# A change to a kernel

A Trainium2 kernel in raw Bass for eight cores. Each change is traced through the code before it is run; then its result is given, and at the end why.

## The inputs

From the reference program:

~~~python
kernel_name = 'mk_adj_resnorm_d2_adj_r2_e01957'
_drawn_inputs = setup_inputs
def setup_inputs(seed: int=0):
    np.random.seed(seed)
    _w = jnp.asarray
    def _rec_inputs():
        import jax
        import jax.numpy as jnp
        _gk = jax.random.key(seed)
        x = -0.0002928 + 1 * jax.random.normal(jax.random.fold_in(_gk, 1), (2048, 512), jnp.float32)
        _a = jax.random.bernoulli(jax.random.fold_in(_gk, 2), 0.000976562, (2048, 2048))
        _a = jnp.logical_or(_a, jnp.swapaxes(_a, -1, -2))
        _a = jnp.logical_or(_a, jnp.eye(2048, dtype=bool))
        _af = _a.astype(jnp.float32)
        adj = _af
        return (x, adj)
    x, adj = _rec_inputs()
    def _L0_gnn_setup():
        import jax, jax.numpy as jnp
        import numpy as np
        N = 2048
        D_IN = 512
        H = 16
        DH = D_IN // H
        ALPHA = 0.2
        MASK_VAL = -65500.0
        key = jax.random.key(seed)
        ks = jax.random.split(key, 7)
        x = jax.random.normal(ks[0], (N, D_IN), dtype=jnp.float32)
        adj = jax.random.randint(ks[1], (N, N), 0, 2).astype(jnp.float32)
        s = 1.0 / np.sqrt(D_IN)
        W_seq = jax.random.normal(ks[2], (D_IN, D_IN), dtype=jnp.float32) * s
        a1 = jax.random.normal(ks[3], (DH,), dtype=jnp.float32) / np.sqrt(DH)
        a2 = jax.random.normal(ks[4], (DH,), dtype=jnp.float32) / np.sqrt(DH)
        W_out = jax.random.normal(ks[5], (D_IN, D_IN), dtype=jnp.float32) * s
        b_out = jax.random.normal(ks[6], (D_IN,), dtype=jnp.float32) * 0.01
        return {'x': x, 'adj': adj, 'W_seq': W_seq, 'a1': a1, 'a2': a2, 'W_out': W_out, 'b_out': b_out}
    _L0_gnn_all = _L0_gnn_setup()
    _L0_gnn_in = {k: v for k, v in _L0_gnn_all.items() if k in ('W_seq', 'a1', 'a2', 'W_out', 'b_out')}
    del _L0_gnn_all
    def _L1_gnn_setup():
        import jax, jax.numpy as jnp
        import numpy as np
        N = 4096
        IN_FEATURES = 512
        OUT_FEATURES = 512
        key = jax.random.key(seed)
        k_x, k_adj, k_w, k_b = jax.random.split(key, 4)
        x = jax.random.normal(k_x, (N, IN_FEATURES), dtype=jnp.float32)
        adj = jax.random.uniform(k_adj, (N, N), dtype=jnp.float32)
        stdv = 1.0 / np.sqrt(OUT_FEATURES)
        weight = jax.random.uniform(k_w, (IN_FEATURES, OUT_FEATURES), dtype=jnp.float32, minval=-stdv, maxval=stdv)
        bias = jax.random.uniform(k_b, (OUT_FEATURES,), dtype=jnp.float32, minval=-stdv, maxval=stdv)
        return {'x': x, 'adj': adj, 'weight': weight, 'bias': bias}
    _L1_gnn_all = _L1_gnn_setup()
    _L1_gnn_in = {k: v for k, v in _L1_gnn_all.items() if k in ('weight', 'bias')}
    del _L1_gnn_all
    return {'x': x, 'adj': adj, 'L0_gnn_W_seq': _L0_gnn_in['W_seq'], 'L0_gnn_a1': _L0_gnn_in['a1'], 'L0_gnn_a2': _L0_gnn_in['a2'], 'L0_gnn_W_out': _L0_gnn_in['W_out'], 'L0_gnn_b_out': _L0_gnn_in['b_out'], 'L1_gnn_weight': _L1_gnn_in['weight'], 'L1_gnn_bias': _L1_gnn_in['bias']}
def setup_inputs(seed=0):
    import zlib
    import numpy as np
    out = dict(_drawn_inputs(seed))
    spreads = {}
    factors = {'L0_gnn_b_out': 3.896, 'L1_gnn_bias': 3.878}
    for name, (base, spread) in spreads.items():
        noise = np.random.default_rng([zlib.crc32(name.encode()), seed]).standard_normal(out[name].shape)
        drawn = base * np.exp(spread * noise) if base else spread * noise
        out[name] = jnp.asarray(drawn.astype(out[name].dtype))
    for name, factor in factors.items():
        out[name] = (out[name] * factor).astype(out[name].dtype)
    return out
~~~

## The kernel

This version passes the check below. Parts that the changes do not touch are left out, as marked.

~~~python
import numpy as np
import concourse.bass as bass
from concourse import mybir
from contextlib import ExitStack
P = 128
N = 2048
D = 512
H = 16
DH = D // H
T = N // P
KC = D // P
CORES = 8
OWN = N // CORES
OT = OWN // P
HALVES = 2
OTHER = T - OT
NR = 1024
RT = NR // P
LISTED = NR - OWN
K = 8
LONG_K = K - 1
# ... lines 22 to 28 stand in the diff
RSTD_AT = 4
HELPED = (SETS - 2, SETS - 1)
HELP = 3
AHEAD = 6
# ... lines 33 to 39 stand in the diff
CV = 2 * C
CW = 2 * CV
CH = 4
NCH = T // CH
BANK = 512
TB = BANK // CW
AG = [(0, 6), (6, 11), (11, 16)]
SLOPE = 0.2
STEEP = 2.0 ** 40
UP = 64.0
FP8_ONE = 56
BY_GPSIMD = [f"edges_in{u}" for u in range(ROWS)] + ["al_in"]
# ... lines 52 to 56 left out
fp8, u8, u32, i32 = mybir.dt.float8e4, mybir.dt.uint8, mybir.dt.uint32, mybir.dt.int32
# ... lines 58 to 65 left out
    def sb(self, name, shape, dt):
        return self.ctx.enter_context(self.nc.sbuf_tensor(name, shape, dt))
    def pb(self, name, shape, dt):
        return self.ctx.enter_context(self.nc.psum_tensor(name, shape, dt))
    def sem(self, name):
        if (self.stage, name) not in self.sems:
            taken = self.again.pop() if self.again else self.nc.alloc_semaphore(f"{self.stage}_{name}")
            self.sems[self.stage, name] = taken
        return self.sems[self.stage, name]
# ... lines 75 to 81 left out
        self.idb = r.sb("idb", [P, P], fp16)
        self.w16 = [[r.sb(f"w_{m}{w}", [P, KC, D], fp16) for w in ("h", "l")] for m in ("out", "gcn")]
        self.bias = r.sb("bias", [P, 2, D], fp32)
        self.x1 = r.sb("x1_own", [P, OT, D], fp32)
        self.g16 = [r.sb(f"edge_sums_{w}", [P, KC, OWN], fp16) for w in ("h", "l")]
class Lists:
    def __init__(self, nc, ctx, io):
        r = Room(nc, ctx, "lists", io)
        self.edges = r.sb("edge_nodes", [P, SETS, K], u32)
# ... lines 91 to 97 stand in the diff
        self.from_own = r.sb("from_own", [P, RT, OWN], fp16)
        self.long_row = r.sb("long_row", [P, RT, P], fp16)
        self.s1 = r.sb("s1", [P, SETS, H], fp32)
        self.xr = r.sb("xr", [P, RT, D], fp32)
        self.x_own_in = r.sem("x_own_in")
# ... lines 103 to 122 stand in the diff
        prod = sb("prod", [P, KC, 2, D], fp32)
        junk = prod[:, 0].rearrange("p a n -> p (a n)").bitcast(fp16)
        wp16 = [sb(f"w{w}", [P, KC, WX], fp16) for w in ("h", "l")]
        av = sb("av", [P, 2, DH], fp32)
        wa = sb("wa", [P, KC, 2 * H], fp32)
        al = prod[:, 2:4].rearrange("p k a n -> p (k a n)").rearrange("p (t i) -> p t i", t=RT)
        own16 = sb("own16", [P, OT, N], fp16)
        w2f = (own16[:].rearrange("p t n -> p (t n)").bitcast(fp32).rearrange("p (k n) -> p k n", k=KC), wf[:])
        picks = sb("picks", [P, OTHER, RC], fp8)
# ... lines 132 to 136 left out
        ids = sb("ids", [P, OTHER, 2], fp16)
        before = sb("before", [P, P], fp16)
        one_each = sb("one_each", [P, OTHER], fp32)
        flag = sb("flag", [P, OTHER], fp32)
        flag16 = sb("flag16", [P, OTHER + 1], fp16)
        sofar = sb("sofar", [P, OTHER + 1], fp16)
        far = sb("far", [P, OTHER], fp32)
        rank = sb("rank", [P, OTHER], fp32)
        idx_own = sb("idx_own", [P, RT], u32)
# ... lines 146 to 152 stand in the diff
        long_far = sb("long_far", [P, RT], fp32)
        long_rank = sb("long_rank", [P, RT], fp32)
        long_picks = sb("long_picks", [P, RT, P], fp16)
        long_data = sb("long_data", [P, RT, 2], fp16)
        psq = [pb(f"psq{u}", [P, D], fp32) for u in range(2)]
        psc = [pb(f"psc{u}", [P, 2 * H], fp32) for u in range(2)]
        small = pb("small", [P, BANK], fp32)
        plong = pb("plong", [P, RT, P], fp16)
        counts = small[:, 0:OTHER + 1]
# ... lines 162 to 164 left out
        long_at = small[:, 80:82]
# ... lines 166 to 169 left out
        edges_in = [sem(f"edges_in{u}") for u in range(ROWS)]
# ... lines 171 to 173 left out
        filled = sem("filled")
        consts_ready = sem("consts_ready")
# ... lines 176 to 186 left out
        scored = sem("scored")
        tile_scored = sem("tile_scored")
        tile_in = [sem(f"tile_in{u}") for u in range(STAGED)]
        seen_counted = sem("seen_counted")
        flag_step = sem("flag_step")
        counted = sem("counted")
        picked = sem("picked")
        listing = sem("listing")
        idx_step = sem("idx_step")
# ... lines 196 to 204 stand in the diff
        long_listed = sem("long_listed")
        long_turned = sem("long_turned")
        block = ctx.enter_context(nc.Block())
        @block.sync
        def _(sp):
            def load_x(b):
                if b == 2:
                    sp.wait_ge(x_split, 2)
                sp.dma_start(xs[b], io["x_t"].rearrange("(k p) n -> p k n", p=P)[:, :, b * CB:(b + 1) * CB]
# ... lines 214 to 220 left out
            for t in range(OT):
                sp.dma_start(rows[t], io["adj"][t * P:(t + 1) * P, :]).then_inc(own_edges_in[t], 16)
# ... lines 223 to 227 left out
            for m, name in enumerate(("b_out", "b_gcn")):
# ... lines 229 to 239 left out
                                 ).then_inc(own_al_in, 16)
                sp.wait_ge(tile_staged, t + 1)
                sp.wait_ge(tile_scored, t + 1)
                sp.dma_start(table[:, t, :], staged[t % STAGED]).then_inc(tile_in[t % STAGED], 16)
            for u in range(STAGED):
                sp.wait_ge(tile_in[u], 16 * len(range(u, T, STAGED)))
            sp.wait_ge(bias_loaded, 32)
        @block.gpsimd
        def _(pool):
# ... lines 249 to 257 stand in the diff
                           allow_small_or_imprecise_dtypes=True).then_inc(consts_ready, 1)
            nc.gpsimd.iota(ranks[:], pattern=[[1, RC]], base=0, channel_multiplier=0,
                           allow_small_or_imprecise_dtypes=True).then_inc(consts_ready, 1)
# ... lines 261 to 267 stand in the diff
            pool.wait_ge(a_loaded, 32)
            pool.wait_ge(w_loaded, 16)
            for k in range(KC):
                for a in range(2):
# ... lines 272 to 308 stand in the diff
                nc.gpsimd.indirect_dma_start(lists.xr[:, t, :], None, io["x_rows"],
                                             bass.IndirectOffsetOnAxis(ap=idx[:, t:t + 1], axis=0)
                                             ).then_inc(lists.x_listed_in, 16)
        @block.scalar
        def _(act):
            def x_cut(b):
                act.wait_ge(x_loaded[b], 16)
                if b >= 2:
                    act.wait_ge(projected, BLOCK * (b - 1))
                    act.wait_ge(scored, BLOCK * (b - 1))
                for c in np.split(np.arange(CB), 2 if b == 0 else 1):
                    at = slice(c[0], c[-1] + 1)
                    nc.scalar.activation(xp[0][:, :, b % 2, at], xs[b][:, :, at], ACT.Copy).then_inc(x_high, 1)
# ... lines 322 to 334 left out
            def count(t):
                if t < OT:
                    act.wait_ge(own_edges_in[t], 16)
                else:
                    act.wait_ge(edges_in[t % ROWS], 16 * ((t - OT) // ROWS + 1))
# ... lines 340 to 342 left out
                nc.scalar.activation(own16[:, t] if t < OT else junk, rows[t % ROWS], ACT.Copy,
# ... lines 344 to 387 left out
        def _(dve):
            def x_low(b):
                for j, c in enumerate(np.split(np.arange(CB), 2 if b == 0 else 1)):
                    at = slice(c[0], c[-1] + 1)
                    dve.wait_ge(x_high, b + 2 if b else j + 1)
                    nc.vector.tensor_tensor(xp[1][:, :, b % 2, at], xs[b][:, :, at], xp[0][:, :, b % 2, at],
                                            ALU.subtract).then_inc(x_split, 1)
            def w2_low(m):
                dve.wait_ge(w2_high[m], 1)
                nc.vector.scalar_tensor_tensor(kept.w16[m][1][:], w2f[m], UP, kept.w16[m][0][:], ALU.mult, ALU.subtract)
            def wa_sum(k):
# ... lines 399 to 429 stand in the diff
            nc.vector.tensor_scalar(far[:], flag[:], -NEVER, NEVER, ALU.mult, ALU.add).then_inc(flag_step, 1)
            dve.wait_ge(counted, 1)
            dve.wait_ge(flag_step, 4)
            nc.vector.tensor_tensor(rank[:], counts[:, 0:OTHER], far[:], ALU.add).then_inc(flag_step, 1)
            nc.vector.tensor_scalar(lists.verdict[:, 0:1], counts[:, OTHER:OTHER + 1], float(LISTED), None, ALU.is_gt)
            dve.wait_ge(consts_ready, 3)
            dve.wait_ge(flag_step, 5)
            for t in range(OTHER):
                nc.vector.tensor_scalar(picks[:, t, :], ranks[:], rank[:, t:t + 1], None, ALU.is_equal,
# ... lines 439 to 442 left out
            nc.vector.tensor_copy(idx[:, OT:RT], listed_at[:, :, 0]).then_inc(idx_ready, 1)
            nc.vector.tensor_scalar(pad[:, OT:RT], listed_at[:, :, 1], -float(N), float(N), ALU.mult,
                                    ALU.add).then_inc(idx_step, 1)
            nc.vector.tensor_scalar(lists.idx_s1[:, OT:RT], listed_at[:, :, 0], float(TABLE // H), None, ALU.mult)
            nc.vector.tensor_copy(listed[:, OT:RT], listed_at[:, :, 1]).then_inc(idx_step, 1)
            nc.vector.tensor_copy(long_data[:, OT:RT, 0], listed_at[:, :, 0]).then_inc(idx_step, 1)
            dve.wait_ge(idx_step, 1)
            nc.vector.tensor_tensor(idx_own[:, OT:RT], listed_at[:, :, 0], pad[:, OT:RT], ALU.add).then_inc(idx_ready, 1)
            for k in range(1, KC):
                wa_sum(k)
            dve.wait_ge(wa_high, 1)
# ... lines 454 to 477 stand in the diff
                                           ALU.mult).then_inc(long_step, 1)
            dve.wait_ge(long_step, 2)
            nc.vector.tensor_copy(long16[:, 0:RT], is_long[:]).then_inc(long_step, 1)
            nc.vector.tensor_tensor_scan(long_sofar[:, 1:RT + 1], one_each[:, 0:RT], is_long[:], 0.0, ALU.mult,
                                         ALU.add).then_inc(long_step, 1)
            nc.vector.tensor_scalar(long_far[:], is_long[:], -NEVER, NEVER, ALU.mult, ALU.add).then_inc(long_step, 1)
            dve.wait_ge(long_counted, 1)
            dve.wait_ge(long_step, 5)
            nc.vector.tensor_tensor(long_rank[:], long_counts[:, 0:RT], long_far[:], ALU.add).then_inc(long_step, 1)
            nc.vector.tensor_scalar(lists.verdict[:, 1:2], long_counts[:, RT:RT + 1], float(P), None, ALU.is_gt)
            dve.wait_ge(long_step, 6)
            for t in range(RT):
                nc.vector.tensor_scalar(long_picks[:, t, :], ranks[:, 0:P], long_rank[:, t:t + 1], None,
                                        ALU.is_equal).then_inc(long_picked, 1)
# ... lines 492 to 498 stand in the diff
            def x_tile(x, k, t):
                return xp[x][:, k, t // BLOCK % 2, t % BLOCK * P:(t % BLOCK + 1) * P]
            def project(t):
                pe.wait_ge(x_split, t // BLOCK + 2 if t >= BLOCK // 2 else 1)
                if t >= 2:
                    pe.wait_ge(tile_staged, t - 1)
                for k in range(KC):
                    for m, (x, w) in enumerate(PARTS):
# ... lines 507 to 509 left out
            def score(t):
                if t >= 2:
                    pe.wait_ge(tile_scored, t - 1)
                for k in range(KC):
                    for m, (x, w) in enumerate(PARTS):
# ... lines 515 to 517 left out
            def count_long():
                pe.wait_ge(long_step, 5)
                nc.tensor.matmul(long_counts, before[:], long16[:], start=True, stop=False)
                nc.tensor.matmul(long_counts, lists.ones16[:], long_sofar[:], start=False, stop=True).then_inc(long_counted, 1)
            def list_long():
                pe.wait_ge(long_picked, RT)
                for t in range(RT):
                    last = nc.tensor.matmul(long_at, long_picks[:, t, :], long_data[:, t, :], start=(t == 0),
                                            stop=(t == RT - 1))
                last.then_inc(long_listed, 1)
                for t in range(RT):
                    last = nc.tensor.transpose(plong[:, t, :], long_picks[:, t, :], kept.idb[:])
# ... lines 530 to 536 stand in the diff
                    last = nc.tensor.matmul(seen[:, j:j + 1], own16[:, t, OWN + j * P:OWN + (j + 1) * P],
                                            lists.ones16[:, 0:1], start=(t == 0), stop=(t == OT - 1))
            last.then_inc(seen_counted, 1)
            pe.wait_ge(consts_ready, 5)
            pe.wait_ge(flag_step, 3)
            nc.tensor.matmul(counts, before[:], flag16[:], start=True, stop=False)
            nc.tensor.matmul(counts, lists.ones16[:], sofar[:], start=False, stop=True).then_inc(counted, 1)
            for t in range(1, BLOCK):
                project(t)
# ... lines 546 to 559 left out
                score(t)
            for t in range(2 * BLOCK, T):
                project(t)
                score(t)
            count_long()
            list_long()
def attend_lists(nc, kept, lists, io):
    with ExitStack() as ctx:
        r = Room(nc, ctx, "lists", io)
# ... lines 569 to 576 stand in the diff
        es = sb("es", [P, 2, K, H], fp32)
        el = sb("el", [P, 2, K, H], fp32)
        ed = sb("ed", [P, 2, K, H], fp32)
        ew = sb("ew", [P, 2, K, H], fp32)
        den = sb("den", [P, SETS, H], fp32)
        den16 = sb("den16", [P, 2, H], fp16)
        long_den = sb("long_den", [P, RT, H], fp32)
        part = sb("part", [P, 2, D], fp16)
        rec = sb("rec", [P, 2, 2, H], fp32)
# ... lines 586 to 599 left out
        gmx = sb("gmx", [2 * H, 1], fp32)
        grow = sb("grow", [1, 2 * H], fp32)
        x1r = sb("x1r", [P, 2, D], fp32)
        xp = sb("xp", [P, 2, 2, D], fp16)
        pacc = [pb(f"pacc{u}", [P, D], fp32) for u in range(4)]
        ph = pb("ph", [P, 2, KC, P], fp16)
        pm = pb("pm", [P, D], fp32)
        pg = [pb(f"pg{u}", [P, 2, OWN], fp32) for u in range(2)]
# ... lines 608 to 616 stand in the diff
        max_turned = sem("max_turned")
        max_row = sem("max_row")
        max_spread = sem("max_spread")
        bounded = sem("bounded")
        longer_counted = sem("longer_counted")
        judged = sem("judged")
        s1_in = [sem(f"s1_in{u}") for u in range(BUFFERS)]
        nodes_in = [sem(f"nodes_in{u}") for u in range(BUFFERS)]
        guarded = sem("guarded")
# ... lines 626 to 663 left out
        def edges_of(n):
            return LONG_K if ORDER[n] == LONG else K
# ... lines 666 to 671 left out
        def mixed_in(n):
            if n == FIRST_MIXED:
                return [t for t in range(RT) if ORDER.index(t) < n]
            return [t for t in range(RT) if ORDER.index(t) == n - 1 >= FIRST_MIXED]
# ... lines 676 to 681 left out
        def _(pool):
            def fetch(n):
                for k in range(edges_of(n)):
                    nc.gpsimd.indirect_dma_start(
                        nodes[:, n % BUFFERS, k, :], None, io["table"],
                        bass.IndirectOffsetOnAxis(ap=lists.edges[:, ORDER[n], k:k + 1], axis=0)
                    ).then_inc(nodes_in[n % BUFFERS], 16)
            def fetch_scores(n):
                if ORDER[n] >= OT:
                    nc.gpsimd.indirect_dma_start(
# ... lines 692 to 694 left out
            def rstd(t):
# ... lines 696 to 699 left out
                nc.gpsimd.tensor_tensor(ve[:, u], mv[:, u, 1:2], consts[:, 0:1], ALU.add).then_inc(rstd_step, 1)
# ... lines 701 to 705 left out
            def weigh_last(n):
                pool.wait_ge(e_ready, n + 1)
                first, at = by_dve(n), (2 * HELP - 1) * HELPED.index(n)
                for k in range(first, K):
                    v = nodes[:, n % BUFFERS, k, 2 * H:TABLE].rearrange("p (h d) -> p h d", h=H)
                    nc.gpsimd.tensor_tensor(v, v, spread(el[:, n % 2, k, :][:, :, None], [P, H, DH]),
                                            ALU.mult).then_inc(last_weighed, 1)
                for j, k in enumerate(range(first + 1, K)):
                    pool.wait_ge(last_weighed, at + HELP + j)
                    total = nodes[:, n % BUFFERS, first, 2 * H:TABLE]
                    nc.gpsimd.tensor_tensor(total, total, nodes[:, n % BUFFERS, k, 2 * H:TABLE],
                                            ALU.add).then_inc(last_weighed, 1)
# ... lines 718 to 724 stand in the diff
                for t in mixed_in(n - RSTD_AT):
                    rstd(t)
                if n < SETS:
                    if n >= BUFFERS:
                        pool.wait_ge(set_summed, n - BUFFERS + 1)
                    fetch_scores(n)
                    if ORDER[n] == LONG:
                        pool.wait_ge(long_found, 1)
                    fetch(n)
# ... lines 734 to 736 left out
        def _(act):
# ... lines 738 to 769 left out
            for n in SLOTS:
                if n - 1 == ORDER.index(LONG):
                    act.wait_ge(den_ready, n)
                    nc.scalar.activation(den16[:, 0], den[:, LONG], ACT.Copy).then_inc(part_high, 1)
# ... lines 774 to 799 left out
        def _(dve):
            def edge_scores(n):
# ... lines 802 to 804 left out
                nc.vector.tensor_tensor(top_s[:, s], s1[:, s], kept.G[:, H:2 * H], ALU.add).then_inc(top_ready, 1)
# ... lines 806 to 808 left out
                nc.vector.tensor_tensor(es[:, u, 0:c], nodes[:, n % BUFFERS, 0:c, H:2 * H],
                                        spread(s1[:, s:s + 1, :], [P, c, H]), ALU.add).then_inc(e_sum, 1)
# ... lines 811 to 824 left out
            def edge_weights(n):
                s, u, c = ORDER[n], n % 2, edges_of(n)
                dve.wait_ge(e_exp, n + 1)
                nc.vector.tensor_tensor(el[:, u, 0:c], ew[:, u, 0:c], spread(lists.is_edge[:, s, 0:c][:, :, None], [P, c, H]),
                                        ALU.mult).then_inc(e_ready, 1)
            def edge_sum(n):
                dve.wait_ge(e_ready, n + 1)
                nc.vector.tensor_reduce(den[:, ORDER[n]], el[:, n % 2, 0:edges_of(n)].rearrange("p k h -> p h k"), AX.X,
                                        ALU.add).then_inc(den_ready, 1)
# ... lines 834 to 839 left out
            def den_sum(t):
# ... lines 841 to 844 left out
                nc.vector.tensor_tensor(rec[:, t % 2, 0], den[:, t], long_den[:, t], ALU.add).then_inc(rec_step, 1)
# ... lines 846 to 848 left out
            def normalise(t):
# ... lines 850 to 852 left out
                nc.vector.tensor_tensor(ht[:, u].rearrange("p (h d) -> p h d", h=H),
                                        bank(ORDER.index(t))[:].rearrange("p (h d) -> p h d", h=H),
# ... lines 855 to 858 left out
            def biased(t):
                dve.wait_ge(mixed, t + 1)
                nc.vector.scalar_tensor_tensor(y[:, t % 2], pm[:], 1.0 / UP, kept.bias[:, 0, :], ALU.mult,
                                               ALU.add).then_inc(y_ready, 1)
            def elu(t):
                u = t % 2
                dve.wait_ge(y_exp, t + 1)
                nc.vector.scalar_tensor_tensor(ye[:, u], y[:, u], 0.0, ye[:, u], ALU.max, ALU.add).then_inc(y_elu, 1)
            def add_x(t):
# ... lines 868 to 875 left out
                nc.vector.scalar_tensor_tensor(z[:, u], ye[:, u], -1.0, lists.xr[:, t, :], ALU.add,
                                               ALU.add).then_inc(z_ready, 1)
# ... lines 878 to 880 left out
            def variance(t):
                dve.wait_ge(stats_ready, t + 1)
                nc.vector.bn_aggr(mv[:, t % 2], st[:, t % 2]).then_inc(var_ready, 1)
            def x_last(t):
                if t == RT - 1:
                    dve.wait_ge(rstd_ready, t + 1)
                    nc.vector.tensor_scalar(x1(t), z[:, t % 2], mv[:, t % 2, 0:1], rs[:, t % 2], ALU.subtract,
                                            ALU.mult).then_inc(x1_ready, 1)
            def x_low(t):
# ... lines 890 to 906 stand in the diff
                dve.wait_ge(max_turned, 1)
                nc.vector.tensor_reduce(gmx[:], pmax[0:2 * H, 0:P], AX.X, ALU.max).then_inc(row_max, 1)
                dve.wait_ge(max_turned, 2)
                nc.vector.tensor_copy(grow[:], pmax[0:1, 0:2 * H]).then_inc(max_row, 1)
                dve.wait_ge(max_spread, 1)
                nc.vector.tensor_copy(kept.G[:], pmax[:, 0:2 * H]).then_inc(bounded, 1)
            def judge():
                dve.wait_ge(longer_counted, 1)
                nc.vector.tensor_copy(lists.verdict[:, 2:3], longer_at).then_inc(judged, 1)
                dve.wait_ge(judged, 1)
                nc.vector.tensor_reduce(kept.dense[:], lists.verdict[:], AX.X, ALU.max)
            def part_low(n):
                dve.wait_ge(part_high, 1)
                nc.vector.tensor_tensor(den16[:, 1], den[:, LONG], den16[:, 0], ALU.subtract).then_inc(part_split, 1)
# ... lines 921 to 936 left out
            for n in SLOTS:
# ... lines 938 to 960 left out
                if n - 1 == ORDER.index(LONG):
# ... lines 962 to 991 left out
        def _(pe):
            def sum_edges(n, ks):
                last = None
                for k in ks:
                    if k < by_dve(n):
                        pe.wait_ge(weighed, weighed_before(n) + k + 1)
                    else:
                        pe.wait_ge(last_weighed, (2 * HELP - 1) * (HELPED.index(n) + 1))
                    if k == 0 and n >= 4:
                        if ORDER[n - 4] == LONG:
# ... lines 1002 to 1004 left out
                    last = nc.tensor.matmul(bank(n)[:], kept.idf[:], nodes[:, n % BUFFERS, k, 2 * H:TABLE], start=(k == 0),
                                            stop=(ORDER[n] == LONG and k == LONG_K - 1))
                return last
            def add_long(t):
                for w in range(2):
                    last = nc.tensor.matmul(bank(ORDER.index(t))[:], lists.long_row[:, t, :], part[:, w], start=False,
# ... lines 1011 to 1020 left out
            def mix(t):
# ... lines 1022 to 1024 left out
                for k in range(KC):
                    for m, (x, w) in enumerate(PARTS):
# ... lines 1027 to 1046 left out
            pe.wait_ge(long_found, 2)
            nc.tensor.matmul(longer_at, lists.ones16[:], longer[:], start=True, stop=True).then_inc(longer_counted, 1)
            for n in SLOTS:
                now = mixed_in(n)
                ks = [] if n >= SETS else range(edges_of(n) if n not in HELPED else by_dve(n) + 1)
                if n - 1 == ORDER.index(LONG):
# ... lines 1053 to 1080 left out
                if ks:
                    sum_edges(n, ks[-3:]).then_inc(set_summed, 1)
                    if n > ORDER.index(LONG):
# ... lines 1084 to 1105 left out
def dense_values(nc, kept, ways, io):
    with ExitStack() as ctx:
        r = Room(nc, ctx, "dense_values", io)
        sb, pb, sem = r.sb, r.pb, r.sem
        V, S2, sc = ways.V, ways.S2, kept.sc
        xs = V[:].rearrange("p t h c -> p (t h c)")[:, 0:2 * KC * N].bitcast(fp32).rearrange("p (k n) -> p k n", k=KC)
        xp = [sb(f"dx{w}", [P, KC, N], fp16) for w in ("h", "l")]
# ... lines 1113 to 1117 left out
        s1r = sb("s1r", [H, N], fp32)
# ... lines 1119 to 1137 left out
        def _(sp):
            sp.dma_start(wf[:], io["w_seq"].rearrange("(k p) n -> p k n", p=P)).then_inc(w_loaded, 16)
            for k in range(KC):
                sp.dma_start(xs[:, k, :], io["x_t"][k * P:(k + 1) * P, :]).then_inc(x_loaded[k], 16)
# ... lines 1142 to 1145 left out
        def _(act):
# ... lines 1147 to 1151 left out
            for k in range(KC):
                act.wait_ge(x_loaded[k], 16)
                nc.scalar.activation(xp[0][:, k], xs[:, k], ACT.Copy).then_inc(x_high, 1)
# ... lines 1155 to 1159 left out
        def _(dve):
# ... lines 1161 to 1169 left out
            for k in range(KC):
                dve.wait_ge(x_high, k + 1)
                nc.vector.tensor_tensor(xp[1][:, k], xs[:, k], xp[0][:, k], ALU.subtract).then_inc(x_split, 1)
# ... lines 1173 to 1191 left out
        def _(pe):
# ... lines 1193 to 1198 left out
            for t in range(T):
                if t >= 2:
                    pe.wait_ge(scaled, 2 * t - 2)
                for k in range(KC):
                    for m, (x, w) in enumerate(PARTS):
# ... lines 1204 to 1206 left out
def dense_rows(nc, kept, ways, io, half):
    with ExitStack() as ctx:
        r = Room(nc, ctx, "dense_rows", io)
        sb, pb, sem = r.sb, r.pb, r.sem
        AB, adjT = ways.AB, ways.adjT
        at = sb(f"at{half}", [P, 2, N], fp32)
        ab = sb(f"ab{half}", [P, 2, N], fp16)
# ... lines 1214 to 1218 left out
        edges_in = [sem(f"edges_in{u}") for u in range(2)]
# ... lines 1220 to 1228 left out
        def _(sp):
# ... lines 1230 to 1234 left out
            for t in range(RT):
# ... lines 1236 to 1238 left out
                sp.dma_start(at[:, t % 2], io["adj"][n:n + P, :]).then_inc(edges_in[t % 2], 16)
            sp.wait_ge(heads_in, 32)
        @block.gpsimd
        def _(pool):
            pool.wait_ge(al_in, 16)
            nc.gpsimd.tensor_copy(ways.al[:], alf[:])
            for t in range(RT):
                pool.wait_ge(edges_in[t % 2], 16 * (t // 2) + 16)
# ... lines 1247 to 1250 left out
        def _(act):
            act.wait_ge(row_step, 4)
            nc.scalar.activation(ea[:], ea[:], ACT.Exp).then_inc(row_exp, 1)
            for t in range(RT):
                for f in range(2):
                    act.wait_ge(edges_turned, 2 * t + f + 1)
                    nc.scalar.activation(adjT[:, t, f * (T // 2):(f + 1) * (T // 2), :], pat[f][:], ACT.Copy,
                                         scale=float(FP8_ONE)).then_inc(edges_out, 1)
        @block.vector
        def _(dve):
            nc.vector.tensor_tensor(t1[:], kept.sc[:, half * RT:(half + 1) * RT, 0, :],
                                    spread(kept.G[:, None, H:2 * H], [P, RT, H]), ALU.add).then_inc(row_step, 1)
# ... lines 1263 to 1295 left out
def dense_attend(nc, ways, io, half):
    with ExitStack() as ctx:
        r = Room(nc, ctx, "dense_attend", io)
        sb, pb, sem = r.sb, r.pb, r.sem
# ... lines 1300 to 1320 left out
        def join(eng, ops, h):
            a = h % 2
            eng.wait_ge(head_out, 2 * h + 2)
            ops.tensor_tensor(pair[:].rearrange("p t s c -> p t (s c)"), esum[a][:, :, 0:CV],
                              esum[a][:, :, CV:CW], ALU.add).then_inc(joined, 1)
# ... lines 1326 to 1328 left out
            for s in range(2):
                eng.wait_ge(pair_step, 3 * h + s + 1)
                ops.tensor_tensor(hid[:, :, h, :], hid[:, :, h, :], pair[:, :, s, :], ALU.add).then_inc(pair_step, 1)
# ... lines 1332 to 1364 left out
        def _(dve):
# ... lines 1366 to 1370 left out
            for h in range(H):
# ... lines 1372 to 1377 left out
                def sign(c):
                    for j in range(CH * c, CH * c + CH // 2):
                        ins = nc.vector.tensor_scalar(edge[a][:, j, :], s1b[a][:], S2[:, h, 0, j:j + 1],
                                                      float(FP8_ONE), ALU.is_gt, ALU.mult)
                    ins.then_inc(dve_sign, 1)
                sign(0)
                for c in range(NCH):
# ... lines 1385 to 1388 left out
                    e = edge[a][:, CH * c:CH * (c + 1), :].rearrange("p j (t i) -> p j t i", t=RT).bitcast(u32)
                    m = adjT[:, :, CH * c:CH * (c + 1), :].rearrange("p t j i -> p j t i").bitcast(u32)
# ... lines 1391 to 1430 left out
        def _(pool):
            def join_plain(it):
                pool.wait_ge(plain_out, 3 * it + 3)
                nc.gpsimd.tensor_tensor(plain[:], asum[:, :, 0:C], asum[:, :, C:CV], ALU.add).then_inc(plain_joined, 1)
# ... lines 1435 to 1448 left out
def dense_finish(nc, kept, ways, io, half):
    with ExitStack() as ctx:
        r = Room(nc, ctx, "dense_finish", io)
        sb, pb, sem = r.sb, r.pb, r.sem
# ... lines 1453 to 1489 left out
        def _(pool):
# ... lines 1491 to 1495 left out
            def rstd(t):
                u = t % 2
                pool.wait_ge(var_ready, t + 1)
                nc.gpsimd.tensor_tensor(ve[:, u], mv[:, u, 1:2], consts[:, 0:1], ALU.add).then_inc(eps_added, 1)
# ... lines 1500 to 1551 left out
        def _(dve):
# ... lines 1553 to 1555 left out
            def biased(t):
                dve.wait_ge(mixed, t + 1)
                nc.vector.scalar_tensor_tensor(y[:, t % 2], pm[t % 2][:], 1.0 / UP, kept.bias[:, 0, :], ALU.mult,
                                               ALU.add).then_inc(y_ready, 1)
            def elu(t):
                u = t % 2
                dve.wait_ge(y_exp, t + 1)
                nc.vector.scalar_tensor_tensor(ye[:, u], y[:, u], 0.0, ye[:, u], ALU.max, ALU.add).then_inc(y_elu, 1)
                dve.wait_ge(y_elu, t + 1)
                dve.wait_ge(x_in[t], 16)
                nc.vector.scalar_tensor_tensor(z[:, u], ye[:, u], -1.0, xr[:, t, :], ALU.add, ALU.add).then_inc(z_ready, 1)
# ... lines 1567 to 1588 left out
            for k in range(KC):
                if half == 0:
                    nc.vector.tensor_copy(ways.sums[:, k], pg[k][:])
                else:
                    nc.vector.tensor_tensor(ways.sums[:, k], ways.sums[:, k], pg[k][:], ALU.add).then_inc(sums_out, 1)
# ... lines 1594 to 1598 left out
        def _(pe):
# ... lines 1600 to 1607 left out
            def mix(t):
# ... lines 1609 to 1611 left out
                for k in range(KC):
                    for m, (x, w) in enumerate(PARTS):
# ... lines 1614 to 1629 left out
def write_own(nc, kept, io):
    with ExitStack() as ctx:
        r = Room(nc, ctx, "write", io)
        sb, pb, sem = r.sb, r.pb, r.sem
# ... lines 1634 to 1655 left out
        def _(pool):
            nc.gpsimd.memset(consts[:, 0:1], EPS).then_inc(consts_set, 1)
            nc.gpsimd.memset(consts[:, 1:2], -0.5).then_inc(consts_set, 1)
            for t in range(OT):
                nc.gpsimd.tensor_tensor(xb[:, t], kept.x1[:, t], kept.bias[:, 1, :], ALU.add).then_inc(xb_ready, 1)
            pool.wait_ge(consts_set, 2)
            for t in range(OT):
                pool.wait_ge(var_ready, t + 1)
                nc.gpsimd.tensor_tensor(ve[:, t], mv[:, t, 1:2], consts[:, 0:1], ALU.add).then_inc(eps_added, 1)
# ... lines 1665 to 1667 left out
        def _(dve):
            for t in range(OT):
                dve.wait_ge(mixed, t + 1)
                dve.wait_ge(xb_ready, t + 1)
                nc.vector.scalar_tensor_tensor(z[:, t], po[t][:], 1.0 / UP, xb[:, t], ALU.mult, ALU.add).then_inc(z_ready, 1)
# ... lines 1673 to 1681 left out
        def _(pe):
            for t in range(OT):
                for k in range(KC):
                    for m, (x, w) in enumerate(PARTS):
# ... lines 1686 to 1688 left out
INPUTS = {"x_t": [D, N], "x_rows": [N, D], "adj": [N, N], "own_cols": [N + P, OWN], "w_seq": [D, D], "a1": [DH],
          "a2": [DH], "w_out": [D, D], "b_out": [D], "w_gcn": [D, D], "b_gcn": [D]}
def build_program():
    nc = bass.Bass("TRN2", target_bir_lowering=False)
    io = {name: nc.dram_tensor(name, shape, fp32, kind="ExternalInput").ap() for name, shape in INPUTS.items()}
    io["out"] = nc.dram_tensor("out", [OWN, D], fp32, kind="ExternalOutput").ap()
    io["table"] = nc.dram_tensor("table", [N, TABLE], fp32, kind="Internal").ap()
    io["s1_rows"] = nc.dram_tensor("s1_rows", [H, N], fp32, kind="Internal").ap()
# ... lines 1697 to 1710 left out
def kernel(x, adj, L0_gnn_W_seq, L0_gnn_a1, L0_gnn_a2, L0_gnn_W_out, L0_gnn_b_out, L1_gnn_weight, L1_gnn_bias):
    from concourse.bass_utils import run_bass_kernel_spmd
    x, adj = np.asarray(x), np.asarray(adj)
# ... lines 1714 to 1717 left out
    for c in range(CORES):
        x_c = np.roll(x, -OWN * c, axis=0)
        adj_c = np.roll(adj, (-OWN * c, -OWN * c), axis=(0, 1))
        own_cols = np.concatenate([adj_c[0:OWN].T, np.zeros((P, OWN), adj.dtype)])
        in_maps.append({"x_t": np.ascontiguousarray(x_c.T), "x_rows": np.ascontiguousarray(x_c),
                        "adj": np.ascontiguousarray(adj_c), "own_cols": np.ascontiguousarray(own_cols), **shared})
    res = run_bass_kernel_spmd(build_program(), in_maps, core_ids=list(range(CORES)))
    return np.concatenate([res.results[c]["out"] for c in range(CORES)], axis=0)
~~~

## The check

Each version is built for the chip and then run in the instruction-level simulator with its race detector on. The run must end, and the outputs must be finite and agree with the reference within bounds. A version can fail by a data race, a semaphore race, a deadlock, NaN or inf, wrong values, a read of memory that it has not written, or a refusal by the build. The simulator fills memory that was never written with NaN and refuses most reads of bytes that still belong to an earlier tile. The race detector takes semaphore waits and drains, with what follows from them, as order. Queue order serves between TensorE's matmuls and transposes, except in the row-tile case below; on another engine it does not order a compute instruction's write after an earlier compute instruction's read, whatever the distance. It also counts as data races, when nothing orders them, two engines on one PSUM bank and 32-partition quadrant, reads included; two matmuls from different row tiles of one tiling mode into one bank and quadrant; and two Pool instructions in which different Q7 cores both read or both write the same 16 partitions, the cores being counted from each operand's start partition. A wait on an engine's compute instruction covers its earlier compute instructions. Most reads of SBUF or PSUM bytes last written under another tensor's name are refused, padding included.

## Change 1, to the kernel above

~~~diff
--- before.py
+++ after.py
@@ -22,7 +22,7 @@
 LONG = RT
 SETS = RT + 1
 BUFFERS = 4
-CODED = [0, 1, 4, 7]
+ROW = N + K
 ORDER = [0, LONG] + list(range(1, RT))
 FIRST_MIXED = 2
 LATE_WEIGHTS = FIRST_MIXED + 1
@@ -33,7 +33,8 @@
 TABLE = D + 2 * H
 BLOCK = 4
 STAGED = 8
-ROWS = 3
+ROWS = 4
+LONG_ROW = 2
 CB = BLOCK * P
 NB = N // CB
 C = DH + 1
@@ -91,7 +92,8 @@
         self.is_edge = r.sb("is_edge", [P, SETS, K], fp32)
         self.idx = r.sb("idx", [P, SETS], u32)
         self.idx_s1 = r.sb("idx_s1", [P, SETS], u32)
-        self.long_least = r.sb("long_least", [P, 1], fp32)
+        self.long_last = r.sb("long_last", [P, 1], fp32)
+        self.eight_ones = r.sb("eight_ones", [P, K], fp32)
         self.verdict = r.sb("verdict", [P, 3], fp32)
         self.ones_row = r.sb("ones_row", [1, P], fp32)
         self.ones16 = r.sb("ones16", [P, P], fp16)
@@ -103,20 +105,23 @@
         self.x_listed_in = r.sem("x_listed_in")
         self.long_edges_in = r.sem("long_edges_in")
         features, held = KC * 2 * CB, BUFFERS * K * TABLE
-        room = r.sb("room", [P, max(held, features + (ROWS + 3) * N)], fp32)
+        room = r.sb("room", [P, max(held, features + (ROWS + 1) * ROW + N)], fp32)
         self.nodes = room[:, 0:held].rearrange("p (u k c) -> p u k c", u=BUFFERS, k=K)
         xs = room[:, 0:features].rearrange("p (u k n) -> p u k n", k=KC, u=2)
         self.xs = [xs[:, 0], xs[:, 1], xs[:, 0], self.xr[:, OT:OT + KC]]
-        edges = room[:, features:features + (ROWS + 3) * N].rearrange("p (u n) -> p u n", n=N)
-        self.rows = [edges[:, u] for u in range(ROWS)]
-        self.node1 = edges[:, ROWS]
-        self.code = [edges[:, ROWS + 1 + u] for u in range(2)]
+        edges = room[:, features:features + (ROWS + 1) * ROW].rearrange("p (u n) -> p u n", n=ROW)
+        self.rows = [edges[:, u, 0:N] for u in range(ROWS)]
+        self.rows_ended = [edges[:, u] for u in range(ROWS)]
+        self.row_ends = edges[:, :, N:ROW]
+        self.rest = edges[:, ROWS, 0:N]
+        self.rest_ended = edges[:, ROWS]
+        self.node = room[:, features + (ROWS + 1) * ROW:features + (ROWS + 1) * ROW + N]
 def prepare(nc, kept, lists, io):
     with ExitStack() as ctx:
         r = Room(nc, ctx, "prepare", io)
         sb, pb, sem = r.sb, r.pb, r.sem
         sc = kept.sc
-        xs, rows, code, node1, idx = lists.xs, lists.rows, lists.code, lists.node1, lists.idx
+        xs, rows, idx = lists.xs, lists.rows, lists.idx
         RC = (RT - OT) * P
         xp = [sb(f"x{w}", [P, KC, 2, CB], fp16) for w in ("h", "l")]
         wf = sb("wf", [P, KC, D], fp32)
@@ -146,7 +151,7 @@
         pad = sb("pad", [P, RT], fp32)
         listed = sb("listed", [P, RT], fp32)
         degree = sb("degree", [P, RT], fp32)
-        top = sb("top", [P, RT, K], fp32)
+        found = sb("found", [P, RT, K], u32)
         is_long = sb("is_long", [P, RT], fp32)
         long16 = sb("long16", [P, RT + 1], fp16)
         long_sofar = sb("long_sofar", [P, RT + 1], fp16)
@@ -196,9 +201,7 @@
         idx_ready = sem("idx_ready")
         al_in = sem("al_in")
         degreed = sem("degreed")
-        coded_by_dve = sem("coded_by_dve")
-        coded = sem("coded")
-        topped = sem("topped")
+        searched = sem("searched")
         long_step = sem("long_step")
         long_counted = sem("long_counted")
         long_picked = sem("long_picked")
@@ -249,9 +252,11 @@
             for m in (before, ids, kept.idf, kept.idb, lists.ones16, lists.ones_row, one_each):
                 nc.gpsimd.memset(m[:], 1.0).then_inc(filled, 1)
             nc.gpsimd.memset(listed[:, 0:OT], 1.0).then_inc(filled, 1)
+            nc.gpsimd.memset(lists.row_ends, 1.0).then_inc(filled, 1)
+            nc.gpsimd.memset(lists.eight_ones[:], 1.0).then_inc(filled, 1)
             for m in (flag16[:, OTHER:OTHER + 1], sofar[:, 0:1], long16[:, RT:RT + 1], long_sofar[:, 0:1]):
                 nc.gpsimd.memset(m, 0.0).then_inc(filled, 1)
-            pool.wait_ge(filled, 12)
+            pool.wait_ge(filled, 14)
             nc.gpsimd.affine_select(out=before[:], in_=before[:], compare_op=ALU.is_gt, fill=0.0, base=0,
                                     pattern=[[1, P]], channel_multiplier=-1).then_inc(consts_ready, 1)
             nc.gpsimd.iota(ids[:, :, 0], pattern=[[P, OTHER]], base=OWN, channel_multiplier=1,
@@ -261,7 +266,7 @@
             for m in (kept.idf, kept.idb):
                 nc.gpsimd.affine_select(out=m[:], in_=m[:], compare_op=ALU.is_equal, fill=0.0, base=0,
                                         pattern=[[-1, P]], channel_multiplier=1).then_inc(consts_ready, 1)
-            nc.gpsimd.iota(node1, pattern=[[1, N]], base=1, channel_multiplier=0,
+            nc.gpsimd.iota(lists.node, pattern=[[1, N]], base=0, channel_multiplier=0,
                            allow_small_or_imprecise_dtypes=True).then_inc(consts_ready, 1)
             nc.gpsimd.iota(long_data[:, 0:OT, 0], pattern=[[P, OT]], base=0, channel_multiplier=1,
                            allow_small_or_imprecise_dtypes=True).then_inc(consts_ready, 1)
@@ -272,37 +277,22 @@
                     nc.gpsimd.tensor_tensor(prod[:, k, a].rearrange("p (h d) -> p h d", h=H),
                                             wf[:, k].rearrange("p (h d) -> p h d", h=H),
                                             spread(av[:, a:a + 1, :], [P, H, DH]), ALU.mult).then_inc(multiplied, 1)
-            others = [t for t in range(RT) if t not in CODED]
             def fetch_edges(t):
                 if t >= ROWS:
                     pool.wait_ge(degreed, t - ROWS + 1)
-                    if t - ROWS in CODED:
-                        pool.wait_ge(coded_by_dve, CODED.index(t - ROWS) + 1)
-                    else:
-                        pool.wait_ge(coded, others.index(t - ROWS) + 1)
+                    pool.wait_ge(searched, t - ROWS + 1)
                 nc.gpsimd.indirect_dma_start(rows[t % ROWS], None, io["adj"],
                                              bass.IndirectOffsetOnAxis(ap=idx[:, t:t + 1], axis=0)
                                              ).then_inc(edges_in[t % ROWS], 16)
-            def encode(t):
-                pool.wait_ge(edges_in[t % ROWS], 16 * ((t - OT) // ROWS + 1))
-                pool.wait_ge(topped, t - 1)
-                pool.wait_ge(consts_ready, 6)
-                nc.gpsimd.tensor_tensor(code[t % 2], rows[t % ROWS], node1, ALU.mult).then_inc(coded, 1)
             def fetch_columns(t):
                 nc.gpsimd.indirect_dma_start(al[:, t, :], None, io["own_cols"],
                                              bass.IndirectOffsetOnAxis(ap=idx_own[:, t:t + 1], axis=0)
                                              ).then_inc(al_in, 16)
             pool.wait_ge(idx_ready, 2)
-            for t in range(OT, OT + ROWS):
+            for t in range(OT, RT):
                 fetch_edges(t)
             pool.wait_ge(wa_step, KC)
-            for t in range(OT, OT + ROWS):
-                fetch_columns(t)
-            for j, t in enumerate(others):
-                encode(t)
-                if OT + ROWS + j < RT:
-                    fetch_edges(OT + ROWS + j)
-            for t in range(OT + ROWS, RT):
+            for t in range(OT, RT):
                 fetch_columns(t)
             pool.wait_ge(x_split, NB + 1)
             for t in range(OT, RT):
@@ -399,31 +389,24 @@
                 dve.wait_ge(multiplied, 2 * k + 2)
                 nc.vector.tensor_reduce(wa[:, k], prod[:, k].rearrange("p a (h d) -> p (a h) d", h=H), AX.X,
                                         ALU.add).then_inc(wa_step, 1)
-            def encode(t):
+            def search(t):
                 if t < OT:
                     dve.wait_ge(own_edges_in[t], 16)
                 else:
                     dve.wait_ge(edges_in[t % ROWS], 16 * ((t - OT) // ROWS + 1))
-                    dve.wait_ge(topped, t - 1)
-                nc.vector.tensor_tensor(code[t % 2], rows[t % ROWS], node1, ALU.mult).then_inc(coded_by_dve, 1)
-            def highest(t):
-                if t in CODED:
-                    dve.wait_ge(coded_by_dve, CODED.index(t) + 1)
-                else:
-                    dve.wait_ge(coded, len([m for m in range(t + 1) if m not in CODED]))
-                nc.vector.max(top[:, t, :], code[t % 2]).then_inc(topped, 1)
+                nc.vector.max_index(found[:, t, :], lists.eight_ones[:], lists.rows_ended[t % ROWS]).then_inc(searched, 1)
             for k in range(0, KC, 2):
                 dve.wait_ge(w_high, k // 2 + 1)
                 nc.vector.scalar_tensor_tensor(wp16[1][:, k:k + 2, 0:D], wf[:, k:k + 2], UP, wp16[0][:, k:k + 2, 0:D],
                                                ALU.mult, ALU.subtract).then_inc(w_split, 1)
             x_low(0)
-            dve.wait_ge(consts_ready, 6)
+            dve.wait_ge(filled, 14)
             for t in range(OT):
-                encode(t)
+                search(t)
             dve.wait_ge(seen_counted, 1)
             nc.vector.tensor_scalar(flag[:], seen, 0.0, None, ALU.is_gt).then_inc(flag_step, 1)
             dve.wait_ge(flag_step, 1)
-            dve.wait_ge(filled, 12)
+            dve.wait_ge(filled, 14)
             nc.vector.tensor_copy(flag16[:, 0:OTHER], flag[:]).then_inc(flag_step, 1)
             nc.vector.tensor_tensor_scan(sofar[:, 1:OTHER + 1], one_each[:], flag[:], 0.0, ALU.mult,
                                          ALU.add).then_inc(flag_step, 1)
@@ -454,24 +437,21 @@
             dve.wait_ge(wa_step, KC)
             nc.vector.scalar_tensor_tensor(wp16[1][:, :, D:WX], wa[:], UP, wp16[0][:, :, D:WX], ALU.mult,
                                            ALU.subtract).then_inc(wa_split, 1)
-            highest(0)
-            highest(1)
             w2_low(1)
             x_low(2)
-            highest(2)
-            encode(4)
-            highest(3)
-            highest(4)
+            search(2)
+            search(3)
             x_low(3)
-            highest(5)
+            search(4)
+            search(5)
             w2_low(0)
-            encode(7)
-            highest(6)
-            highest(7)
-            dve.wait_ge(topped, RT)
-            nc.vector.tensor_scalar(lists.is_edge[:, 0:RT], top[:], 0.0, None, ALU.is_gt)
-            nc.vector.tensor_scalar(lists.edges[:, 0:RT], top[:], -1.0, 0.0, ALU.add, ALU.max)
-            nc.vector.tensor_copy(long_data[:, :, 1], top[:, :, K - 1]).then_inc(long_step, 1)
+            search(6)
+            search(7)
+            dve.wait_ge(searched, RT)
+            nc.vector.tensor_scalar(lists.is_edge[:, 0:RT], found[:], float(N), None, ALU.is_lt)
+            nc.vector.scalar_tensor_tensor(lists.edges[:, 0:RT], found[:], float(N), found[:], ALU.is_lt, ALU.mult)
+            nc.vector.tensor_scalar(long_data[:, :, 1], found[:, :, K - 1], -1.0, float(N), ALU.mult,
+                                    ALU.add).then_inc(long_step, 1)
             dve.wait_ge(degreed, RT)
             dve.wait_ge(idx_step, 3)
             nc.vector.scalar_tensor_tensor(is_long[:], degree[:], float(K), listed[:], ALU.is_gt,
@@ -492,7 +472,7 @@
             dve.wait_ge(long_listed, 1)
             nc.vector.tensor_copy(idx[:, LONG:LONG + 1], long_at[:, 0:1])
             nc.vector.tensor_scalar(lists.idx_s1[:, LONG:LONG + 1], long_at[:, 0:1], float(TABLE // H), None, ALU.mult)
-            nc.vector.tensor_copy(lists.long_least[:], long_at[:, 1:2])
+            nc.vector.tensor_scalar(lists.long_last[:], long_at[:, 1:2], -1.0, float(N), ALU.mult, ALU.add)
             nc.vector.tensor_copy(lists.s1[:, 0:OT], sc[:, 0:OT, 0, :])
         @block.tensor
         def _(pe):
@@ -530,7 +510,7 @@
                 last.then_inc(long_turned, 1)
             pe.wait_ge(w_split, KC // 2)
             project(0)
-            pe.wait_ge(filled, 12)
+            pe.wait_ge(filled, 14)
             pe.wait_ge(degreed, OT)
             for j in range(OTHER):
                 for t in range(OT):
@@ -569,8 +549,7 @@
         sb, pb, sem = r.sb, r.pb, r.sem
         nodes, s1, idx = lists.nodes, lists.s1, lists.idx
         wh, wl = kept.w16[0]
-        node1, code = lists.node1, lists.code
-        top2 = sb("top2", [P, K], fp32)
+        found2 = sb("found2", [P, K], u32)
         longer = sb("longer", [P, 1], fp16)
         guard = sb("guard", [P, SETS, H], fp32)
         top_s = sb("top_s", [P, SETS, H], fp32)
@@ -608,9 +587,8 @@
         pden = pm[:, 0:RT * H].rearrange("p (t h) -> p t h", t=RT)
         longer_at = pm[:, RT * H:RT * H + 1]
         pmax = pm[:, RT * H + P:RT * H + 2 * P]
-        numbered = sem("numbered")
-        long_coded = sem("long_coded")
-        long_topped = sem("long_topped")
+        long_masked = sem("long_masked")
+        long_searched = sem("long_searched")
         long_found = sem("long_found")
         node_max = sem("node_max")
         row_max = sem("row_max")
@@ -718,7 +696,7 @@
             for c, value in enumerate((EPS, -0.5, -1.0)):
                 nc.gpsimd.memset(consts[:, c:c + 1], value).then_inc(consts_set, 1)
             pool.wait_ge(consts_set, 3)
-            nc.gpsimd.indirect_dma_start(lists.rows[LONG % ROWS], None, io["adj"],
+            nc.gpsimd.indirect_dma_start(lists.rows[LONG_ROW], None, io["adj"],
                                          bass.IndirectOffsetOnAxis(ap=idx[:, LONG:LONG + 1], axis=0)
                                          ).then_inc(lists.long_edges_in, 16)
             for n in range(SETS + RSTD_AT + 1):
@@ -890,17 +868,16 @@
                 dve.wait_ge(x1_ready, 2 * t + 2)
                 nc.vector.tensor_tensor(xp[:, t % 2, 1], x1(t), xp[:, t % 2, 0], ALU.subtract).then_inc(x_split, 1)
             def find_long():
-                nc.vector.scalar_tensor_tensor(code[0], node1, lists.long_least[:], node1, ALU.is_lt,
-                                               ALU.mult).then_inc(numbered, 1)
-                dve.wait_ge(numbered, 1)
                 dve.wait_ge(lists.long_edges_in, 16)
-                nc.vector.tensor_tensor(code[1], lists.rows[LONG % ROWS], code[0], ALU.mult).then_inc(long_coded, 1)
-                dve.wait_ge(long_coded, 1)
-                nc.vector.max(top2[:], code[1]).then_inc(long_topped, 1)
-                dve.wait_ge(long_topped, 1)
-                nc.vector.tensor_scalar(lists.edges[:, LONG], top2[:], -1.0, 0.0, ALU.add, ALU.max).then_inc(long_found, 1)
-                nc.vector.tensor_scalar(lists.is_edge[:, LONG], top2[:], 0.0, None, ALU.is_gt)
-                nc.vector.tensor_scalar(longer[:], top2[:, LONG_K:K], 0.0, None, ALU.is_gt).then_inc(long_found, 1)
+                nc.vector.scalar_tensor_tensor(lists.rest, lists.node, lists.long_last[:], lists.rows[LONG_ROW],
+                                               ALU.is_gt, ALU.mult).then_inc(long_masked, 1)
+                dve.wait_ge(long_masked, 1)
+                nc.vector.max_index(found2[:], lists.eight_ones[:], lists.rest_ended).then_inc(long_searched, 1)
+                dve.wait_ge(long_searched, 1)
+                nc.vector.scalar_tensor_tensor(lists.edges[:, LONG], found2[:], float(N), found2[:], ALU.is_lt,
+                                               ALU.mult).then_inc(long_found, 1)
+                nc.vector.tensor_scalar(lists.is_edge[:, LONG], found2[:], float(N), None, ALU.is_lt)
+                nc.vector.tensor_scalar(longer[:], found2[:, LONG_K:K], float(N), None, ALU.is_lt).then_inc(long_found, 1)
             def bound_scores():
                 nc.vector.tensor_reduce(smax[:], kept.sc[:].rearrange("p t s h -> p (s h) t"), AX.X,
                                         ALU.max).then_inc(node_max, 1)
~~~

### Trace

1. The hunks, in order.
   - `CODED` goes and `ROW = N + K` = 2056 comes. `ROWS` 3→4, with `LONG_ROW = 2`.
   - `Lists`: `long_least` becomes `long_last`; `eight_ones` [P, 8] fp32 is new.
   - `room` is carved anew: `rows`, `rows_ended`, `row_ends`, `rest`, `rest_ended`, `node`.
   - `prepare`: `top` becomes `found` (u32). Semaphores `coded_by_dve`, `coded`, `topped` become `searched`.
   - Pool: two more memsets, `filled` target 14, a zero-based iota, no `encode`, and all edge fetches before all column fetches.
   - DVE: `search(t)` uses `max_index`; the tail computes `is_edge`, `edges`, `long_data` and `long_last` from indices. The tensor wait becomes 14.
   - `attend_lists`: `top2` becomes `found2`, `find_long` is rewritten, and the long row lands in `rows[LONG_ROW]`.

2. Room layout. `features` = 4·2·512 = 4096 and `held` = 4·8·544 = 17408. Row slots start at 4096, 6152, 8208, 10264; `rest` is 12320..14368 with ends to 14376; `node` is 14376..16424. The size stays max(17408, 16424) = 17408, as before (the old sum was 16384). All views share the name `room`, so the other-name rule is not met. `eight_ones` adds 32 bytes and the rest are swaps of equal size; growth is small.

3. Do the attend-stage node buffers overwrite what `find_long` needs? Each buffer holds 4352 words. `fetch(0)` writes 0..4352 and misses `rows[2]`, `rest` and `node`. Before `fetch(1)` Pool executes `pool.wait_ge(long_found, 1)`. That increment follows the DVE's wait on `long_searched`, so the mask and the search have ended. Buffers 2 and 3, which cover `rest` and `node`, are fetched later in Pool's program. The ends of `rest` at 14368 lie in buffer 3, untouched until n=3. Closed by the `long_found` wait.

4. Who writes the new bytes before the first read? `row_ends` is memset over all five slots, the fifth for `rest_ended`. `eight_ones` is memset as well. The `filled` count is 7+1+1+1+4 = 14. DVE waits `filled` 14 before `search(0)`. Edge DMAs and the `rest` write cover only 0:N, so the ends survive. `rest` 0:N is written by `scalar_tensor_tensor` before its search, with `long_masked` between them. No unwritten byte is read.

5. Four row slots by hand. t=2 and t=3 go to rows 2 and 3 without a wait, since own tiles use rows 0 and 1. t=4 goes to row 0 after `degreed` 1 and `searched` 1; t=5 to row 1 after 2 and 2; t=6 to row 2 after 3 and 3; t=7 to row 3 after 4 and 4. Read waits: t=2..5 want 16 on semaphores 2, 3, 0, 1; t=6 and t=7 want 16·(4//4+1) = 32, likewise 16·(5//4+1) = 32. The second DMA on a semaphore is issued only after the first was waited on through `searched`. Both readers, ACT's count and DVE's search, are waited for. No race or mixed count remains.

6. Can Pool and DVE wait on each other? Pool blocks at t=6 for `searched` 3, which is `search(2)`. Before it DVE needs `idx_ready` work, `multiplied` and `x_low(2)`. The multiplications precede the fetches in Pool's program. `search(2)` and `search(3)` need only edges 2 and 3, already issued. t=7 needs `searched` 4, also before `x_low(3)`. `search(6)` and `search(7)` follow. DVE and Pool therefore form no cycle.

7. What of ACT? `x_low(2)` needs ACT's `x_cut(2)`. If ACT ran `count(6)` or `count(7)` before it, `search(2)` would never come. ACT's call order is left out. Formerly t=7 came after `encode(5)`, which needed `topped` 4, behind `x_low(2)`; so `count(7)` was already behind `x_cut(2)`. For t=6 the old wait was `degreed` 4 and Pool's own `encode(3)`, which needed only `topped` 2, so the printed lines do not settle it. Columns now come earlier than the old last three, after `searched` 4 rather than after the encodes; the consumers of `al_in` are left out too.

8. Did the removed waits carry other orders? `consts_ready` 6 and `coded` ordered Pool's iotas before DVE. `long_data[:, 0:OT, 0]` is a Pool iota, read by the tensor engine in `list_long`. DVE still waits `multiplied` 8 on Pool instructions issued after that iota, and the tensor engine waits `long_picked` from DVE later. `ranks` keeps `consts_ready` 3. `lists.node` is read in the next stage's block. The chain holds.

9. Values. Eight equal ones are searched: does each take a successive occurrence? The Trainium skill treats `MATCH_VALUE_LOAD` + `FIND_INDEX_8` as two instructions and does not say how duplicates match. The eight end ones guarantee at least eight matches; with successive matching the slots hold the lowest eight neighbours, then N and up. `is_lt` N marks edges, and the product sends fillers to node 0 with weight 0.

10. Long rows. `long_data` takes 2048 − index, from −7 to 2048, exact in fp16. `long_last` = 2048 − that recovers the eighth index. Unused long slots give 0, hence 2048, so no node exceeds it and all eight hits are fillers. `node > long_last` leaves the ninth neighbour onwards; seven are kept and the eighth feeds `longer`. This mirrors the old downward search.

11. Operands. `max_index` takes fp32 [P, 8] and [P, 2056] in SBUF and writes u32 [P, 8]. The u32 comparisons are converted to fp32, and the Vector page gives exactness below 2^24. All operands start at partition 0, so the skill's quadrant hang does not apply. `searched` RT is waited on before `found` is read, covering the same-engine hazard.

12. Weighing: no certain fault appears. The riskiest new access is `max_index` over `rest_ended` while node fetches reuse `room`, closed by `pool.wait_ge(long_found, 1)`. What stays open is duplicate matching and ACT's unseen order at t=6, which would be a hang. The forecast is a pass.

Verdict before the run: it passes the check (chance of passing: 80 in 100).

### Result

The version passed the check. It also gave the right result on a Trainium2 chip.

## Why change 1 passed

A near version failed with a data race:

~~~text
RaceCondition: Single-core race (core 0)
WRITE(room) without proper synchronization with prior op WRITE(room) that updates lists_long_edges_in to 16, but this WRITE only waited on lists_long_edges_in >= 0. Both are SDMA packets (numbered per (queue, engine) ring, over the whole run, in the order their producers registered them): prior is packets on SWDGE queue 0 (qPoolDynamic) engines 0,1,2,3,4,5,6,7,8,9,10,11,12,13,14,15 (#18 on engine 0); current is packets on SWDGE queue 0 (qPoolDynamic) engines 0,1,2,3,4,5,6,7,8,9,10,11,12,13,14,15 (#26 on engine 0): same ring (engine 0), but no packet from #18 up to (not including) #26 carries D [cut]
[cut]
~~~

From that version to this one:

~~~diff
--- before.py
+++ after.py
@@ -35,4 +35,5 @@
 STAGED = 8
 ROWS = 4
+LONG_ROW = 2
 CB = BLOCK * P
 NB = N // CB
@@ -696,5 +697,5 @@
                 nc.gpsimd.memset(consts[:, c:c + 1], value).then_inc(consts_set, 1)
             pool.wait_ge(consts_set, 3)
-            nc.gpsimd.indirect_dma_start(lists.rows[LONG % ROWS], None, io["adj"],
+            nc.gpsimd.indirect_dma_start(lists.rows[LONG_ROW], None, io["adj"],
                                          bass.IndirectOffsetOnAxis(ap=idx[:, LONG:LONG + 1], axis=0)
                                          ).then_inc(lists.long_edges_in, 16)
@@ -869,5 +870,5 @@
             def find_long():
                 dve.wait_ge(lists.long_edges_in, 16)
-                nc.vector.scalar_tensor_tensor(lists.rest, lists.node, lists.long_last[:], lists.rows[LONG % ROWS],
+                nc.vector.scalar_tensor_tensor(lists.rest, lists.node, lists.long_last[:], lists.rows[LONG_ROW],
                                                ALU.is_gt, ALU.mult).then_inc(long_masked, 1)
                 dve.wait_ge(long_masked, 1)
~~~

The risky place is the long-row fetch. Pool issues it into `room`, then runs `fetch(0)` with no wait on `lists.long_edges_in`. Each node buffer holds 8·544 = 4352 words, so `fetch(0)` writes words 0 to 4352, and its last edge, k = 7, writes 3808 to 4352.

The near version kept `lists.rows[LONG % ROWS]`. With `ROWS` = 4, that is 8 % 4 = 0, and row 0 starts at word 4096. Words 4096 to 4352 then have two DMA writers. The message's two writes of `room`, both on the Pool queue and the first raising `lists_long_edges_in` to 16, are the long-row fetch (#18), which raises that semaphore, and the k = 7 fetch, eight later (#26), the only fetch before the `long_found` wait that reaches row 0. The Trainium skill's DMA page states the same rule: one queue or engine does not order two DMAs' writes; a completion wait does.

`LONG_ROW = 2` puts the row's data at 8208 to 10256, clear of buffer 0. Its first 496 words lie in buffer 1 (4352 to 8704) and the rest in buffer 2. Those fetches come after `pool.wait_ge(long_found, 1)`, which follows the DVE's wait on the row and its read.

In the kernel before the change, `ROWS` = 3 made `LONG % ROWS` 2, so the row began at 8192, behind the same protection.

The trace in hindsight. The forecast was right. Step 3 decided it: `fetch(0)` "misses `rows[2]`, `rest` and `node`", and `long_found` guards `fetch(1)`. It did not say that row 0 would have overlapped by 256 words. Step 12 names the search of `rest_ended` as riskiest; the near run points to the long-row DMA's placement.

Step 10 is false in "from −7 to 2048": under step 9's successive matching the eighth index is at least 7, so the top is 2041; fp16 exactness still holds.

Step 9 rested on a guess about duplicates, and the right results in the simulator and on the chip support it for these inputs. Step 7 rested on left-out ACT lines; the run ended, so that order does not hang. It also omits that columns 2 to 4 now come later, after `searched` 4.

To carry over. When a change alters the slot count behind a modulo index into a shared buffer, recompute the selected slot's words against every DMA issued before the first wait that covers that slot's reader.
